# A change to a kernel

A Trainium2 kernel in raw Bass. Each change is traced through the code before it is run; then its result is given, and at the end why.

## The inputs

From the reference program:

~~~python
kernel_name = 'mk_decoder_postln_d1_seqx_r4_3c8a14'
~~~

The reference program's inputs, by name, type and shape:

~~~text
x: float32 [16, 128, 256]
ctx_1024: float32 [16, 128, 256]
L0_attn_wq: float32 [16, 256, 16]
L0_attn_bq: float32 [16, 1, 16]
L0_attn_wk: float32 [16, 256, 16]
L0_attn_bk: float32 [16, 1, 16]
L0_attn_wv: float32 [16, 256, 16]
L0_attn_bv: float32 [16, 1, 16]
L0_attn_wo: float32 [256, 256]
L0_attn_bo: float32 [256]
L0_xattn_w: float32 [256]
L0_xattn_u: float32 [256]
L0_ffn_Wg: float32 [8, 256]
L0_ffn_W1: float32 [8, 256, 1024]
L0_ffn_b1: float32 [8, 1024]
L0_ffn_W2: float32 [8, 1024, 256]
L0_ffn_b2: float32 [8, 256]
~~~

## The kernel

This version passes the check below. Parts that the changes do not touch are left out, as marked.

~~~python
from contextlib import ExitStack
import concourse.bass as bass
from concourse import mybir
F32 = mybir.dt.float32
F32R = mybir.dt.float32r
F16 = mybir.dt.float16
BF16 = mybir.dt.bfloat16
ALU = mybir.AluOpType
ACT = mybir.ActivationFunctionType
AX_X = mybir.AxisListType.X
P = 128
EPS = 1e-5
def decoder_layer(nc, x, ctx_in, wq, wk, wv, wo, cols, bv, bo, wg, w1, b1, w2, b2, out):
    B, S, D = x.shape
    E, _, F = w1.shape
    H = 16
    DH = D // H
    C = D // P
    HC = H // C
    HQ = HC // 2
    FC = F // P
    G = FC // 2
    PAIR = 2
    NPAIR = B // PAIR
    TOK = PAIR * S
    BOTH = 2 * TOK
    VW = DH + 1
    QUADS = PAIR * C * 2
    UNITS = PAIR * C
    SLOTS = 2 * G
    RING = 4
    PW = C * F // G
    assert S == P and C == 2 and DH == 16 and BOTH == 512 and NPAIR * PAIR == B
    assert SLOTS * E > ROUTE_STEP[-1] and E % 2 == 0
    with ExitStack() as ctx:
        def sb(name, shape, dt=F32):
            return ctx.enter_context(nc.sbuf_tensor(name, shape, dt))
        def sem(name):
            return ctx.enter_context(nc.semaphore(name))
        ident = sb("ident", [P, P])
        head_mask = sb("head_mask", [P, HC])
# ... lines 42 to 45 left out
        bqk = sb("bqk", [P, 2, C])
# ... lines 47 to 67 left out
        q_hi = sb("q_hi", [P, C, PAIR * S], F32R)
        q_lo = sb("q_lo", [P, C, PAIR * S], F32R)
        k_both = sb("k_both", [P, 2, C, PAIR * S])
        k_hi = sb("k_hi", [P, C, PAIR * S], F32R)
        kd = sb("kd", [P, 2, PAIR, HC, S], F32R)
# ... lines 73 to 76 left out
        neg_max = sb("neg_max", [P, QUADS, HQ])
        probs = sb("probs", [P, 2, 2, HQ, S])
# ... lines 79 to 115 left out
        h_hi = sb("h_hi", [P, G, BOTH], F32R)
        h_lo = sb("h_lo", [P, G, BOTH], F32R)
# ... lines 118 to 127 left out
        up_ps = [ctx.enter_context(nc.psum_tensor(f"up_ps{i}", [P, BOTH], F32)) for i in range(2)]
        down_ps = [ctx.enter_context(nc.psum_tensor(f"down_ps{i}", [P, 512], F32)) for i in range(2)]
        bank = [ctx.enter_context(nc.psum_tensor(f"bank{i}", [P, 512], F32)) for i in range(4)]
        def group(w, g):
            return w.rearrange("p (c f) -> p c f", c=C)[:, :, g * F // G:(g + 1) * F // G]
        def by_chunk(t):
            return t[:].rearrange("p (c n) -> p c n", c=C)
        def by_head(t):
            return t[:].rearrange("p (h t) -> p h t", h=HQ)
        def by_tile(t):
            return t[:].rearrange("p (j d) -> p j d", j=PAIR)
        def by_cjt(t):
            return t[:].rearrange("p (c j t) -> p c j t", c=C, j=PAIR)
        consts_loaded = sem("consts_loaded")
        masks_made = sem("masks_made")
        proj_loaded = sem("proj_loaded")
        proj_hi_ready = sem("proj_hi_ready")
# ... lines 145 to 152 left out
        xt_ready = sem("xt_ready")
        q_ps = sem("q_ps")
        k_ps = sem("k_ps")
        v_ps = sem("v_ps")
        q_hi_ready = sem("q_hi_ready")
        q_ready = sem("q_ready")
        k_hi_ready = sem("k_hi_ready")
        k_rest_ready = sem("k_rest_ready")
        kd_ready = sem("kd_ready")
        v_step = sem("v_step")
        scores_ps = sem("scores_ps")
        max_ready = sem("max_ready")
        shifted = sem("shifted")
        probs_ready = sem("probs_ready")
        pt_ps = sem("pt_ps")
        pt_hi_ready = sem("pt_hi_ready")
        pt_ready = sem("pt_ready")
        pv_ps = sem("pv_ps")
        inv_ready = sem("inv_ready")
        att_ready = sem("att_ready")
        att_t_ps = sem("att_t_ps")
        att_hi_ready = sem("att_hi_ready")
# ... lines 175 to 222 left out
        up_done = sem("up_done")
        gelu_done = sem("gelu_done")
        h_hi_ready = sem("h_hi_ready")
        h_ready = sem("h_ready")
        down_done = sem("down_done")
        added = sem("added")
        CONSTS = 8
        def first(p):
            return isinstance(p, int) and p == 0
        block = ctx.enter_context(nc.Block())
        @block.sync
        def _(sp):
            def load_pair(p):
                sp.wait_ge(xt_ps, p)
                sp.wait_ge(x_bo_ready, p)
                sp.dma_start(x_in[:], x[bass.ds(PAIR * p, PAIR)].rearrange("j s d -> s j d")).then_inc(x_loaded, 16)
                sp.wait_ge(ctx_t_ps, p)
                sp.dma_start(ctx_sb[:], ctx_in[bass.ds(PAIR * p, PAIR)].rearrange("j s d -> s j d")).then_inc(ctx_loaded, 16)
            def load_w1(e, n, parity, reused=True):
                if reused:
                    sp.wait_ge(w1_ready, G * (n - 1))
                w = w1[e] if isinstance(e, int) else w1[bass.ds(e, 1)].rearrange("a r f -> (a r) f")
                sp.dma_start(w1_raw[:, parity].rearrange("p (c f) -> p c f", c=C), w.rearrange("(c p) f -> p c f", p=P))\
                    .then_inc(w1_loaded[parity], 16)
            def load_w2(e, n, parity, reused=True):
                if reused:
                    sp.wait_ge(w2_ready, G * (n - 1))
                w = w2[e] if isinstance(e, int) else w2[bass.ds(e, 1)].rearrange("a r d -> (a r) d")
                sp.dma_start(w2_raw[:, parity].rearrange("p (c d) -> p c d", c=FC), w.rearrange("(c p) d -> p c d", p=P))\
                    .then_inc(w2_loaded[parity], 16)
            def store(b):
                sp.wait_ge(out_ready, b + 1)
                sp.dma_start(out[bass.ds(PAIR * b, PAIR)].rearrange("j s d -> s j d"), acc[:]).then_inc(stored, 16)
                sp.wait_ge(stored, 16 * (b + 1))
                sp.sem_inc(acc_free, 1)
            sp.sem_inc(acc_free, 1)
            sp.dma_start(x_in[:], x[0:PAIR].rearrange("j s d -> s j d")).then_inc(x_loaded, 16)
            for i, w in enumerate((wq, wk, wv, wo)):
                sp.dma_start(projections[:, i], w.rearrange("(c p) d -> p c d", p=P)).then_inc(proj_loaded, 16)
            sp.dma_start(bqk[:], cols[:, 0:2, :]).then_inc(consts_loaded, 16)
            sp.dma_start(wu[:], cols[:, 2:4, :]).then_inc(consts_loaded, 16)
            sp.dma_start(bv_all[:], bv.rearrange("(a d) -> a d", a=1).to_broadcast([P, D])).then_inc(consts_loaded, 16)
            sp.dma_start(bo_all[:], bo.rearrange("(a d) -> a d", a=1).to_broadcast([P, D])).then_inc(consts_loaded, 16)
            for c in range(C):
                sp.dma_start(wg_raw[:, c, :], wg[c]).then_inc(consts_loaded, 16)
            sp.dma_start(b1_all[:], b1).then_inc(consts_loaded, 16)
            sp.dma_start(b2_raw[:], b2).then_inc(consts_loaded, 16)
            sp.dma_start(ctx_sb[:], ctx_in[0:PAIR].rearrange("j s d -> s j d")).then_inc(ctx_loaded, 16)
            load_w1(0, 0, 0, reused=False)
            load_w2(0, 0, 0, reused=False)
            load_w1(1, 1, 1, reused=False)
            sp.wait_ge(proj_ready, 4)
            load_w2(1, 1, 1, reused=False)
            load_pair(1)
            def load_weights(b):
                for e in range(E):
                    load_w1((e + 2) % E, b * E + (e + 2), e % 2)
                    load_w2((e + 2) % E, b * E + (e + 2), e % 2)
            with sp.Fori(0, NPAIR - 2) as b:
                load_weights(b)
                load_pair(b + 2)
                store(b)
            load_weights(NPAIR - 2)
            store(NPAIR - 2)
            with sp.Fori(0, E // 2 - 1) as k:
                for j in range(2):
                    load_w1(k * 2 + (j + 2), k * 2 + ((NPAIR - 1) * E + j + 2), j)
                    load_w2(k * 2 + (j + 2), k * 2 + ((NPAIR - 1) * E + j + 2), j)
            store(NPAIR - 1)
        @block.tensor
        def _(pe):
            def product(ps, hi, lo, rhs_hi, rhs_lo, first=True, last=True):
                nc.tensor.matmul(ps, hi, rhs_hi, start=first, stop=False)
                nc.tensor.matmul(ps, hi, rhs_lo, start=False, stop=False)
                return nc.tensor.matmul(ps, lo, rhs_hi, start=False, stop=last)
            def project(ps, which, c):
                for kc in range(C):
                    cols = slice(c * P, (c + 1) * P)
                    mm = product(ps, proj_hi[:, which, kc, cols], proj_lo[:, which, kc, cols],
                                 xt_hi[:, kc, :], xt_lo[:, kc, :], kc == 0, kc == C - 1)
                return mm
            def project_rows(ps, which, j):
                for kc in range(C):
                    rows = slice(j * S, (j + 1) * S)
                    mm = product(ps, xt_hi[:, kc, rows], xt_lo[:, kc, rows],
                                 proj_hi[:, which, kc, :], proj_lo[:, which, kc, :], kc == 0, kc == C - 1)
                return mm
            def turn(dst, src):
                for c in range(C):
                    for j in range(PAIR):
                        mm = nc.tensor.transpose(dst[:, c, j * S:(j + 1) * S], src[:, j, c * P:(c + 1) * P], ident[:])
                return mm
            def scores(p, u):
                c, j = divmod(u, PAIR)
                if j == 0:
                    pe.wait_ge(kd_ready, C * p + (c + 1))
                rows = slice(j * S, (j + 1) * S)
                if u == 2:
                    pe.wait_ge(att_ready, UNITS * p + 2)
                for i in range(2):
                    if u % 2:
                        pe.wait_ge(shifted, QUADS * p + (2 * u - 1 + i))
                    heads = slice(i * HQ, (i + 1) * HQ)
                    product(by_head(bank[i]), q_hi[:, c, rows], q_lo[:, c, rows],
                            kd[:, 0, j, heads, :], kd[:, 1, j, heads, :]).then_inc(scores_ps, 1)
            def turn_probs(p, u):
                if u == 0 and not first(p):
                    pe.wait_ge(x2_ready, p)
                for i in range(2):
                    g = 2 * u + i
                    pe.wait_ge(probs_ready, QUADS * p + (g + 1))
                    for h in range(HQ):
                        mm = nc.tensor.transpose(by_head(bank[2 + i])[:, h, :], probs[:, u % 2, i, h, :], ident[:])
                    mm.then_inc(pt_ps, 1)
            def weigh_values(p, u):
                c, j = divmod(u, PAIR)
                if u == 0:
                    pe.wait_ge(v_step, 5 * (p + 1))
                if u % 2 == 0:
                    pe.wait_ge(shifted, QUADS * p + (2 * u + 4))
                for i in range(2):
                    pe.wait_ge(pt_ready, QUADS * p + (2 * u + i + 1))
                    for h in range(HQ):
                        slot = i * HQ + h
                        ps = bank[u % 2][:, slot * VW:(slot + 1) * VW]
                        head = c * HC + i * HQ + h
                        hi, lo = pt_hi[:, i, h, :], pt_lo[:, i, h, :]
                        nc.tensor.matmul(ps, hi, v_hi[:, j, head, :], start=True, stop=False)
                        nc.tensor.matmul(ps, hi, v_mid[:, j, head, :], start=False, stop=False)
                        nc.tensor.matmul(ps, hi, v_lo[:, j, head, :], start=False, stop=False)
# ... lines 353 to 355 left out
            def attend(p, s):
                if s == X_STEP:
                    pe.wait_ge(x_loaded, 16 * (p + 1))
                    turn(by_chunk(bank[0]), x_in).then_inc(xt_ps, 1)
                if s == QK_STEP:
                    if first(p):
                        pe.wait_ge(proj_ready, 2)
                    else:
                        pe.wait_ge(ctx_t_ready, p)
                    pe.wait_ge(xt_ready, p + 1)
                    project(by_chunk(bank[1])[:, 0, :], 0, 0)
                    project(by_chunk(bank[1])[:, 1, :], 0, 1).then_inc(q_ps, 1)
                    project(by_chunk(bank[2])[:, 0, :], 1, 0)
                    project(by_chunk(bank[2])[:, 1, :], 1, 1).then_inc(k_ps, 1)
                if s == V_STEP:
                    if first(p):
                        pe.wait_ge(proj_ready, 4)
                    else:
                        pe.wait_ge(x2_biased, p)
                    project_rows(by_tile(bank[3])[:, 0, :], 2, 0)
                    project_rows(by_tile(bank[3])[:, 1, :], 2, 1).then_inc(v_ps, 1)
                if s == SCORE_STEP[0]:
                    pe.wait_ge(q_ready, p + 1)
                    if not first(p):
                        pe.wait_ge(exps_ready, p)
                for u in range(UNITS):
                    if s == SCORE_STEP[u]:
                        scores(p, u)
                    if s == TURN_STEP[u]:
                        turn_probs(p, u)
                    if s == VALUE_STEP[u]:
                        weigh_values(p, u)
                if s == ATT_STEP:
                    pe.wait_ge(att_ready, UNITS * (p + 1))
                    turn(by_chunk(bank[2]), att).then_inc(att_t_ps, 1)
                if s == WO_STEP:
                    pe.wait_ge(att_t_ready, p + 1)
                    project_rows(by_tile(bank[3])[:, 0, :], 3, 0)
                    project_rows(by_tile(bank[3])[:, 1, :], 3, 1).then_inc(wo_ps, 1)
                if s == CTX_STEP:
                    pe.wait_ge(ctx_loaded, 16 * (p + 1))
                    turn(by_chunk(bank[1]), ctx_sb).then_inc(ctx_t_ps, 1)
                if s == Y1_STEP:
                    pe.wait_ge(y1_ready, p + 1)
                    turn(by_chunk(bank[0]), y1).then_inc(y1t_ps, 1)
                if s == BACK_STEP:
                    pe.wait_ge(mix_ready, p + 1)
                    for j in range(PAIR):
                        for c in range(C):
                            mm = nc.tensor.transpose(by_tile(bank[2])[:, j, c * P:(c + 1) * P], mix[:, c, j, :], ident[:])
                    mm.then_inc(x2_ps, 1)
            def route(b, part):
                if part == 0:
                    pe.wait_ge(x2_ready, b + 1)
                    for c in range(C):
                        for t in range(PAIR):
                            mm = nc.tensor.transpose(bank[c][:, t * S:(t + 1) * S], x2[:, t, c * P:(c + 1) * P], ident[:])
                        mm.then_inc(x2t_ps, 1)
                if part == 1:
                    if first(b):
                        pe.wait_ge(dve_setup, DVE_SETUP)
                    pe.wait_ge(x2t_ready, C * (b + 1))
                    for kc in range(C):
                        mm = product(bank[2][:, 0:TOK], wg_hi[:, kc, :], wg_lo[:, kc, :],
                                     next_hi[:, kc, :], next_lo[:, kc, :], kc == 0, kc == C - 1)
                    mm.then_inc(logits_t_ps, 1)
                if part == 2:
                    pe.wait_ge(logits_t_ready, b + 1)
                    for t in range(PAIR):
                        mm = nc.tensor.transpose(bank[3][:, t * P:(t + 1) * P], logits_t[:, t * S:(t + 1) * S], ident[:])
                    mm.then_inc(logits_ps, 1)
                if part == 4:
                    pe.wait_ge(gate_ready, b + 1)
                    for t in range(PAIR):
                        mm = nc.tensor.transpose(bank[2][0:E, t * S:(t + 1) * S], next_gate[:, t, :], ident[:])
                    mm.then_inc(gate_t_ps, 1)
                if part == 5:
                    pe.wait_ge(gate_t_ready, b + 1)
                    for t in range(PAIR):
                        rows = slice(t * S, (t + 1) * S)
                        mm = product(by_tile(bank[3])[:, t, :], gt_hi[:, rows], gt_lo[:, rows], b2_hi[:], b2_lo[:])
                    mm.then_inc(b2_ps, 1)
# ... lines 438 to 447 left out
            def down(n, g):
                pe.wait_ge(w2_ready, G * n + (g + 1))
                pe.wait_ge(h_ready, G * n + (g + 1))
                for k in range(2):
                    c = 2 * g + k
                    for t in range(PAIR):
                        cols = slice(k * TOK + t * S, k * TOK + (t + 1) * S)
                        mm = product(down_ps[t][:, 0:D], h_hi[:, g, cols], h_lo[:, g, cols],
                                     w2h[:, c, :], w2l[:, c, :], c == 0, c == FC - 1)
                        if c == FC - 1:
                            mm.then_inc(down_done, 1)
            def expert(n, g):
                if g < G:
                    up(n, g)
                else:
                    down(n, g - G)
            pe.wait_ge(masks_made, MASKS)
            for s in ALL_STEPS:
                attend(0, s)
                if s in ROUTE_STEP:
                    route(0, ROUTE_STEP.index(s))
            with pe.Fori(0, NPAIR - 1) as b:
                pe.wait_ge(x2t_moved, b * 2 + 2)
                for e in range(E):
                    for g in range(SLOTS):
                        s = e * SLOTS + g
                        expert(b * E + e, g)
# ... lines 475 to 485 left out
                for g in range(SLOTS):
                    expert(e + (NPAIR - 1) * E, g)
        @block.scalar
        def _(act):
            def attend(p, s):
                if s == X_STEP:
                    act.wait_ge(xt_ps, p + 1)
                    nc.scalar.activation(xt_hi[:], by_chunk(bank[0]), ACT.Copy).then_inc(xt_hi_ready, 1)
                if s == QK_STEP:
                    act.wait_ge(q_ps, p + 1)
                    for dst in (q_all, q_hi):
                        for c in range(C):
                            a = nc.scalar.activation(dst[:, c, :], by_chunk(bank[1])[:, c, :], ACT.Identity,
                                                     bias=bq_scaled[:, c:c + 1], scale=DH ** -0.5)
                    a.then_inc(q_hi_ready, 1)
                    act.wait_ge(k_ps, p + 1)
                    for dst in (k_both[:, 0], k_hi):
                        for c in range(C):
                            a = nc.scalar.activation(dst[:, c, :], by_chunk(bank[2])[:, c, :], ACT.Identity,
                                                     bias=bqk[:, 1, c:c + 1])
                    a.then_inc(k_hi_ready, 1)
                for u in range(UNITS):
                    if s == EXP_STEP[u]:
                        for i in range(2):
                            act.wait_ge(shifted, QUADS * p + (2 * u + i + 1))
                            nc.scalar.activation(probs[:, u % 2, i], probs[:, u % 2, i], ACT.Exp).then_inc(probs_ready, 1)
                    if s == TURN_STEP[u]:
                        for i in range(2):
                            g = 2 * u + i
                            act.wait_ge(pt_ps, QUADS * p + (g + 1))
                            if u > 0:
                                act.wait_ge(pv_ps, QUADS * p + (g - 1))
                            nc.scalar.activation(pt_hi[:, i], by_head(bank[2 + i]), ACT.Copy).then_inc(pt_hi_ready, 1)
                if s == ATT_STEP:
                    act.wait_ge(att_t_ps, p + 1)
                    nc.scalar.activation(xt_hi[:], by_chunk(bank[2]), ACT.Copy).then_inc(att_hi_ready, 1)
                if s == CTX_STEP:
                    act.wait_ge(ctx_t_ps, p + 1)
                    nc.scalar.activation(ctx_t[:], by_cjt(bank[1]), ACT.Copy).then_inc(ctx_t_ready, 1)
                if s == XEXP_STEP:
                    act.wait_ge(y1t_ps, p + 1)
                    k = by_cjt(bank[0])
                    nc.scalar.activation(exp_k[:], k, ACT.Exp)
                    nc.scalar.activation(inc_b[:, :, :, 2:S], k[:, :, :, 1:S - 1], ACT.Exp, scale=-1.0)
                    for c in range(C):
                        nc.scalar.activation(exp_uk[:, c], k[:, c], ACT.Exp, bias=wu[:, 1, c:c + 1])
                    a = nc.scalar.activation(y1t[:], k, ACT.Copy)
                    a.then_inc(exps_ready, 1)
            def route(b, part):
                if part == 0:
                    for c in range(C):
                        act.wait_ge(x2t_ps, C * b + (c + 1))
                        nc.scalar.activation(next_hi[:, c, :], bank[c][:, 0:TOK], ACT.Copy).then_inc(x2t_hi_ready, 1)
                if part == 1:
                    act.wait_ge(logits_t_ps, b + 1)
                    nc.scalar.activation(logits_t, bank[2][:, 0:TOK], ACT.Copy).then_inc(logits_t_ready, 1)
                if part == 3:
                    act.wait_ge(route_step, 4 * b + 2)
                    nc.scalar.activation(route_exps[:], logits[:], ACT.Exp).then_inc(route_exp, 1)
                if part == 4:
                    act.wait_ge(gate_t_ps, b + 1)
                    nc.scalar.activation(gt_hi, bank[2][0:E, 0:TOK], ACT.Copy).then_inc(gate_hi_ready, 1)
            def hidden_hi(n, g):
                act.wait_ge(gelu_done, G * n + (g + 1))
                nc.scalar.activation(h_hi[:, g, :], h_all[:, g, :], ACT.Copy).then_inc(h_hi_ready, 1)
            def hidden(n, e, g):
                act.wait_ge(up_done, G * n + (g + 1))
                for k in range(2):
                    bias = (b1_all[:, e * FC + 2 * g + k:e * FC + 2 * g + k + 1] if isinstance(e, int)
# ... lines 555 to 562 left out
            def move():
                nc.scalar.activation(x2t_hi[:], next_hi[:].bitcast(F32), ACT.Copy).then_inc(x2t_moved, 1)
            def split_projection(i):
                nc.scalar.activation(proj_hi[:, i], projections[:, i], ACT.Copy).then_inc(proj_hi_ready, 1)
            act.wait_ge(proj_loaded, 16 * 4)
            split_projection(0)
            split_projection(1)
            attend(0, X_STEP)
            split_projection(2)
            split_projection(3)
            act.wait_ge(consts_loaded, 16 * CONSTS)
            nc.scalar.activation(bq_scaled[:], bqk[:, 0, :], ACT.Copy, scale=DH ** -0.5).then_inc(act_setup, 1)
            nc.scalar.activation(b2_hi[:], b2_raw[:], ACT.Copy).then_inc(act_setup, 1)
            act.wait_ge(dve_setup, 1)
            nc.scalar.activation(wg_hi[:, :, 0:E], wg_raw[:], ACT.Copy).then_inc(act_setup, 1)
            act.wait_ge(act_setup, 3)
            for s in ALL_STEPS[X_STEP + 1:]:
                attend(0, s)
                if s == V_STEP:
                    nc.scalar.activation(decay[:, 0, :], wu[:, 0, :], ACT.Exp, scale=-1.0)
                    nc.scalar.activation(decay[:, 1, :], wu[:, 0, :], ACT.Exp).then_inc(decay_ready, 1)
                if s in ROUTE_STEP:
                    route(0, ROUTE_STEP.index(s))
                if s == MOVE_STEP:
                    move()
            with act.Fori(0, NPAIR - 1) as b:
                for e in range(E):
                    for g in range(SLOTS):
# ... lines 591 to 609 left out
        def _(dve):
            def low(dst, src, hi):
                return nc.vector.tensor_tensor(dst, src, hi.bitcast(F32), ALU.subtract)
            def moments_of(src, which, step, base):
# ... lines 614 to 621 left out
                i.then_inc(step, 1)
            def norm(src, dst, which, rstd_done, base):
                dve.wait_ge(rstd_done, base + 1)
                for j in range(len(src)):
                    i = nc.vector.tensor_scalar(dst[j], src[j], moments[:, which, j, 0:1], rstd[:, which, j:j + 1],
                                                ALU.subtract, ALU.mult)
                return i
            def diagonal(p, c, part):
                if c == 0 and part == 0:
                    dve.wait_ge(k_rest_ready, p + 1)
                if c > 0 and part == 0:
                    dve.wait_ge(scores_ps, QUADS * p + 2 * PAIR * c)
                for h in (2 * part, 2 * part + 1):
                    i = nc.vector.tensor_scalar(kd[:, :, :, h, :], k_both[:, :, c, :].rearrange("p a (j t) -> p a j t", j=PAIR),
                                                head_mask[:, h:h + 1], None, ALU.mult)
                if h == HC - 1:
                    i.then_inc(kd_ready, 1)
            def heads(t):
                return t[:].rearrange("p j (h e) -> p j h e", h=H)
            def attend(p, s):
                if s == X_STEP:
                    dve.wait_ge(xt_hi_ready, p + 1)
                    low(xt_lo[:], by_chunk(bank[0]), xt_hi[:]).then_inc(xt_ready, 1)
                if s == QK_STEP + 1:
                    dve.wait_ge(q_hi_ready, p + 1)
                    low(q_lo[:], q_all[:], q_hi[:]).then_inc(q_ready, 1)
                    dve.wait_ge(k_hi_ready, p + 1)
                    low(k_both[:, 1], k_both[:, 0], k_hi[:]).then_inc(k_rest_ready, 1)
                if s == V_STEP:
                    dve.wait_ge(v_ps, p + 1)
                    for j in range(PAIR):
                        i = nc.vector.tensor_tensor(v_all[:, j], by_tile(bank[3])[:, j], bv_all[:], ALU.add)
                    i.then_inc(v_step, 1)
                if s == VSPLIT_STEP:
                    dve.wait_ge(v_step, 5 * p + 1)
                    nc.vector.tensor_copy(v_hi[:, :, :, 0:DH], heads(v_all)).then_inc(v_step, 1)
                    dve.wait_ge(v_step, 5 * p + 2)
                    nc.vector.tensor_tensor(heads(v_all), heads(v_all), v_hi[:, :, :, 0:DH], ALU.subtract).then_inc(v_step, 1)
                    dve.wait_ge(v_step, 5 * p + 3)
                    nc.vector.tensor_copy(v_mid[:, :, :, 0:DH], heads(v_all)).then_inc(v_step, 1)
                    dve.wait_ge(v_step, 5 * p + 4)
                    nc.vector.tensor_tensor(v_lo[:, :, :, 0:DH], heads(v_all), v_mid[:, :, :, 0:DH], ALU.subtract).then_inc(v_step, 1)
                for c in range(C):
                    for part in range(HC // 2):
                        if s == DIAGONAL_STEP[c][part]:
                            diagonal(p, c, part)
                for u in range(UNITS):
                    c, j = divmod(u, PAIR)
                    if s == SCORE_STEP[u]:
                        for i in range(2):
                            g = 2 * u + i
                            dve.wait_ge(scores_ps, QUADS * p + (g + 1))
                            nc.vector.tensor_reduce(neg_max[:, g, :], by_head(bank[i]), AX_X, ALU.max,
                                                    negate=True).then_inc(max_ready, 1)
                        for i in range(2):
                            g = 2 * u + i
                            dve.wait_ge(max_ready, QUADS * p + (g + 1))
                            if u >= 2:
                                dve.wait_ge(pt_ps, QUADS * p + (g - 3))
                            nc.vector.tensor_tensor(probs[:, u % 2, i], by_head(bank[i]),
                                                    neg_max[:, g, :].rearrange("p (h a) -> p h a", a=1).to_broadcast([P, HQ, S]),
                                                    ALU.add).then_inc(shifted, 1)
                    if s == TURN_STEP[u]:
                        for i in range(2):
                            g = 2 * u + i
                            dve.wait_ge(pt_hi_ready, QUADS * p + (g + 1))
                            nc.vector.tensor_tensor(pt_lo[:, i], by_head(bank[2 + i]), pt_hi[:, i], ALU.subtract)\
                                .then_inc(pt_ready, 1)
                    if s == VALUE_STEP[u]:
                        dve.wait_ge(pv_ps, QUADS * p + (2 * u + 2))
                        rows = bank[u % 2][:, 0:HC * VW].rearrange("p (h e) -> p h e", h=HC)
                        nc.vector.reciprocal(inv_sum[:, u, :], rows[:, :, DH]).then_inc(inv_ready, 1)
                        dve.wait_ge(inv_ready, UNITS * p + (u + 1))
                        nc.vector.tensor_tensor(att[:, j, c * P:(c + 1) * P].rearrange("p (h e) -> p h e", h=HC), rows[:, :, 0:DH],
                                                inv_sum[:, u, :].rearrange("p (h a) -> p h a", a=1).to_broadcast([P, HC, DH]),
                                                ALU.mult).then_inc(att_ready, 1)
                if s == ATT_STEP:
                    dve.wait_ge(att_hi_ready, p + 1)
                    low(xt_lo[:], by_chunk(bank[2]), xt_hi[:]).then_inc(att_t_ready, 1)
                if s == WO_STEP:
                    dve.wait_ge(wo_ps, p + 1)
# ... lines 703 to 740 left out
            def over_experts(v):
                return v[:].rearrange("p (t a) -> p t a", a=1).to_broadcast([P, PAIR, E])
            def route(b, part):
                if part == 0:
                    for c in range(C):
                        dve.wait_ge(x2t_hi_ready, C * b + (c + 1))
                        low(next_lo[:, c, :], bank[c][:, 0:TOK], next_hi[:, c, :]).then_inc(x2t_ready, 1)
                if part == 2:
                    dve.wait_ge(logits_ps, b + 1)
                    lg = bank[3][:, 0:PAIR * P].rearrange("p (t e) -> p t e", t=PAIR)[:, :, 0:E]
                    nc.vector.tensor_reduce(route_max[:], lg, AX_X, ALU.max, negate=True).then_inc(route_step, 1)
                    dve.wait_ge(route_step, 4 * b + 1)
                    nc.vector.tensor_tensor(logits[:], lg, over_experts(route_max), ALU.add).then_inc(route_step, 1)
                if part == 3:
                    dve.wait_ge(route_exp, b + 1)
                    nc.vector.tensor_reduce(route_sum[:], route_exps[:], AX_X, ALU.add).then_inc(route_step, 1)
                    dve.wait_ge(route_step, 4 * b + 3)
                    nc.vector.reciprocal(route_inv[:], route_sum[:]).then_inc(route_step, 1)
                    dve.wait_ge(route_step, 4 * b + 4)
                    nc.vector.tensor_tensor(next_gate[:], route_exps[:], over_experts(route_inv), ALU.mult).then_inc(gate_ready, 1)
                if part == 4:
                    dve.wait_ge(gate_hi_ready, b + 1)
                    low(gt_lo, bank[2][0:E, 0:TOK], gt_hi).then_inc(gate_t_ready, 1)
                if part == 5:
                    dve.wait_ge(b2_ps, b + 1)
                    nc.vector.tensor_tensor(x2[:], by_tile(bank[3]), x2[:], ALU.add).then_inc(x2_biased, 1)
            def take_gates(b):
                dve.wait_ge(gate_ready, b + 1)
                nc.vector.tensor_copy(gate[:], next_gate[:]).then_inc(gates_taken, 1)
            def hidden_lo(n, g):
                dve.wait_ge(h_hi_ready, G * n + (g + 1))
                low(h_lo[:, g, :], h_all[:, g, :], h_hi[:, g, :]).then_inc(h_ready, 1)
            def add_expert(n, e, first=False):
                for t in range(PAIR):
                    dve.wait_ge(down_done, PAIR * n + (t + 1))
                    weight = gate[:, t, e:e + 1] if isinstance(e, int) else gate[:, t, bass.ds(e, 1)]
                    nc.vector.scalar_tensor_tensor(out=acc[:, t, :], in0=down_ps[t][:, 0:D], scalar=weight,
                                                   in1=x2[:, t, :] if first else acc[:, t, :],
                                                   op0=ALU.mult, op1=ALU.add).then_inc(added, 1)
            def split_w2(n, parity, half):
                dve.wait_ge(w2_loaded[parity], 16 * (half + 1))
                for g in range(G):
                    cols = slice(g * PW, (g + 1) * PW)
                    nc.vector.tensor_copy(w2_hi[:, cols], w2_raw[:, parity, cols]).then_inc(w2_hi_ready, 1)
            def split_w1(n, parity, half, groups):
                if 0 in groups:
                    dve.wait_ge(w1_loaded[parity], 16 * (half + 1))
                for g in groups:
                    nc.vector.tensor_copy(group(w1_hi[:], g), group(w1_raw[:, parity], g)).then_inc(w1_hi_ready, 1)
            def expert(n, e, g, parity, half, start=False, last=False):
                if 0 < g < G:
                    hidden_lo(n, g - 1)
                if g == G - 1:
                    hidden_lo(n, g)
                if g in W1_GROUPS and not last:
                    split_w1(n + 1, 1 - parity, half + parity, W1_GROUPS[g])
                if g == SLOTS - 1:
                    add_expert(n, e, start)
                    if not last:
                        split_w2(n + 1, 1 - parity, half + parity)
            def move():
                nc.vector.tensor_copy(x2t_lo[:], next_lo[:].bitcast(F32)).then_inc(x2t_moved, 1)
            def finish(b, part):
                tiles = [acc[:, t] for t in range(PAIR)]
                if part == 0:
                    dve.wait_ge(added, PAIR * E * (b + 1))
                    moments_of(tiles, 2, ln3_step, b)
                else:
                    norm(tiles, tiles, 2, ln3_rstd, b).then_inc(out_ready, 1)
            def split_projection(i):
                dve.wait_ge(proj_hi_ready, i + 1)
                low(proj_lo[:, i], projections[:, i], proj_hi[:, i]).then_inc(proj_ready, 1)
            nc.vector.memset(wg_hi[:].bitcast(F32), 0.0)
            nc.vector.memset(spare[:], 0.0)
# ... lines 815 to 822 left out
            nc.vector.tensor_tensor_scan(ramp[:], ones[:], ones[:], 0.0, ALU.mult, ALU.add).then_inc(dve_setup, 1)
            dve.wait_ge(dve_setup, 3)
            nc.vector.tensor_scalar(ramp[:], ramp[:], -2.0, 0.0, ALU.add, ALU.max)
            split_projection(0)
            split_projection(1)
            attend(0, X_STEP)
            split_projection(2)
            split_projection(3)
            dve.wait_ge(masks_made, MASKS)
            for s in ALL_STEPS[X_STEP + 1:]:
                attend(0, s)
                if s == WO_STEP:
                    split_w1(0, 0, 0, range(G))
                if s == REC_STEP[-1]:
                    split_w2(0, 0, 0)
                if s == V_STEP:
                    dve.wait_ge(act_setup, 3)
                    low(wg_lo[:, :, 0:E], wg_raw[:], wg_hi[:, :, 0:E])
                    low(b2_lo[:], b2_raw[:], b2_hi[:]).then_inc(dve_setup, 1)
                if s == ATT_STEP:
                    dve.wait_ge(decay_ready, 1)
                    for i in range(2):
                        for c in range(C):
                            a = nc.vector.tensor_scalar(decay_row[:, i, c, :], ones[:], decay[:, i, c:c + 1], None, ALU.mult)
                    a.then_inc(dve_setup, 1)
                    dve.wait_ge(dve_setup, DVE_SETUP)
                if s in ROUTE_STEP:
                    route(0, ROUTE_STEP.index(s))
                if s == MOVE_STEP:
                    move()
            take_gates(0)
# ... lines 854 to 891 left out
        def _(pool):
# ... lines 893 to 899 left out
            def attend(p, s):
                if s == X_STEP:
                    pool.wait_ge(x_loaded, 16 * (p + 1))
                    if not first(p):
                        pool.wait_ge(y1_sum, p)
                    for j in range(PAIR):
                        i = nc.gpsimd.tensor_tensor(x_bo[:, j], x_in[:, j], bo_all[:], ALU.add)
                    i.then_inc(x_bo_ready, 1)
                if s == WO_STEP:
                    root(0, PAIR, ln1_step, ln1_eps, ln1_rstd, p)
                if s == MIX_A_STEP:
                    pool.wait_ge(xa_step, 6 * p + 2)
                    pool.wait_ge(exps_ready, p + 1)
                    nc.gpsimd.tensor_tensor(y1t[:], y1t[:], scan_a[:], ALU.add).then_inc(mix_a_ready, 1)
                if s == BACK_STEP:
                    root(1, PAIR, ln2_step, ln2_eps, ln2_rstd, p)
            def split_w2(n, g, parity):
                pool.wait_ge(w2_hi_ready, G * n + (g + 1))
                cols = slice(g * PW, (g + 1) * PW)
                nc.gpsimd.tensor_tensor(w2_lo[:, cols], w2_raw[:, parity, cols], w2_hi[:, cols].bitcast(F32),
                                        ALU.subtract).then_inc(w2_ready, 1)
            def split_w1(n, g, parity):
                pool.wait_ge(w1_hi_ready, G * n + (g + 1))
                nc.gpsimd.tensor_tensor(group(w1_lo[:], g), group(w1_raw[:, parity], g), group(w1_hi[:], g).bitcast(F32),
                                        ALU.subtract).then_inc(w1_ready, 1)
            def expert(n, g, parity, last=False):
                if g < G - 1:
                    split_w2(n, g + 1, parity)
                elif g < SLOTS - 1 and not last:
                    split_w1(n + 1, g - (G - 1), 1 - parity)
                elif g == SLOTS - 1 and not last:
                    split_w2(n + 1, 0, 1 - parity)
            def finish(b):
                root(2, PAIR, ln3_step, ln3_eps, ln3_rstd, b)
            nc.gpsimd.memset(ident[:], 0.0).then_inc(masks_made, 1)
            nc.gpsimd.memset(head_mask[:], 1.0).then_inc(masks_made, 1)
            nc.gpsimd.memset(power[:], -0.5)
            nc.gpsimd.memset(eps_row[:], EPS).then_inc(masks_made, 1)
            pool.wait_ge(masks_made, 3)
            nc.gpsimd.affine_select(out=ident[:], in_=ident[:], compare_op=ALU.not_equal, fill=1.0,
                                    base=0, pattern=[[-1, P]], channel_multiplier=1).then_inc(masks_made, 1)
            nc.gpsimd.affine_select(out=head_mask[:], in_=head_mask[:], compare_op=ALU.is_ge, fill=0.0,
                                    base=0, pattern=[[-DH, HC]], channel_multiplier=1).then_inc(masks_made, 1)
            pool.wait_ge(masks_made, 5)
            nc.gpsimd.affine_select(out=head_mask[:], in_=head_mask[:], compare_op=ALU.is_ge, fill=0.0,
                                    base=DH - 1, pattern=[[DH, HC]], channel_multiplier=-1).then_inc(masks_made, 1)
            pool.wait_ge(consts_loaded, 16 * CONSTS)
            attend(0, X_STEP)
            for s in ALL_STEPS[X_STEP + 1:]:
                attend(0, s)
                if s == WO_STEP:
                    for g in range(G):
                        split_w1(0, g, 0)
            split_w2(0, 0, 0)
            with pool.Fori(0, NPAIR - 1) as b:
                for e in range(E):
                    for g in range(SLOTS):
                        attend(b + 1, e * SLOTS + g)
                        expert(b * E + e, g, e % 2)
                finish(b)
            first_n = (NPAIR - 1) * E
            for g in range(SLOTS):
                expert(first_n, g, 0)
            with pool.Fori(0, E // 2 - 1) as k:
                for j in range(1, 3):
                    for g in range(SLOTS):
                        expert(k * 2 + (first_n + j), g, j % 2)
            for g in range(SLOTS):
                expert(NPAIR * E - 1, g, 1, last=True)
            finish(NPAIR - 1)
X_STEP, QK_STEP, V_STEP, VSPLIT_STEP = 1, 3, 5, 13
SCORE_STEP = [8, 10, 24, 26]
EXP_STEP = [12, 13, 28, 29]
TURN_STEP = [14, 17, 30, 32]
VALUE_STEP = [16, 19, 31, 34]
ATT_STEP, CTX_STEP, WO_STEP, NORM1_STEP, Y1_STEP = 36, 37, 38, 40, 42
XEXP_STEP, MIX_A_STEP, BACK_STEP, NORM2_STEP = 44, 51, 53, 55
DIAGONAL_STEP = [[4, 5, 5, 6], [19, 20, 21, 22]]
REC_STEP = [48, 49, 50, 52]
ROUTE_STEP = [57, 59, 60, 61]
GATE_STEP = [0, 2]
W1_GROUPS = {2: [0], 3: [1], 4: [2, 3]}
MOVE_STEP = 61
ALL_STEPS = range(64)
MASKS = 6
DVE_SETUP = 5
def kernel(**inputs):
    import numpy as _np
    import concourse.bacc as _bacc
    from concourse.bass_utils import run_bass_kernel_spmd as _run
    a = {k.replace("L0_", ""): _np.asarray(v) for k, v in inputs.items()}
    D = a["x"].shape[2]
    E, F = a["ffn_b1"].shape
    by_in = lambda w: w.transpose(1, 0, 2).reshape(D, D)
    laid = {
        "x": a["x"], "ctx": a["ctx_1024"],
        "wq": by_in(a["attn_wq"]), "wk": by_in(a["attn_wk"]), "wv": by_in(a["attn_wv"]), "wo": a["attn_wo"].T,
        "cols": _np.stack([a[k].reshape(D // 128, 128).T for k in ("attn_bq", "attn_bk", "xattn_w", "xattn_u")], axis=1),
        "bv": a["attn_bv"].reshape(D), "bo": a["attn_bo"],
        "wg": a["ffn_Wg"].T.reshape(D // 128, 128, E),
        "w1": a["ffn_W1"],
        "b1": a["ffn_b1"].reshape(E, F // 128, 128).transpose(2, 0, 1).reshape(128, E * F // 128),
        "w2": a["ffn_W2"], "b2": a["ffn_b2"],
    }
    nc = _bacc.Bacc("TRN2", target_bir_lowering=False, num_devices=1)
    arrays, args = {}, []
    for name, v in laid.items():
        arrays[f"in_{name}_dram"] = _np.ascontiguousarray(v)
        args.append(nc.dram_tensor(f"in_{name}_dram", v.shape, mybir.dt.from_np(v.dtype), kind="ExternalInput").ap())
    out = nc.dram_tensor("out_dram", a["x"].shape, F32, kind="ExternalOutput").ap()
    decoder_layer(nc, *args, out)
    return _run(nc, [arrays], core_ids=[0]).results[0]["out_dram"]
~~~

## The check

Each version is built for the chip and then run in the instruction-level simulator with its race detector on. The run must end, and the outputs must be finite and agree with the reference within bounds. A version can fail by a data race, a semaphore race, a deadlock, NaN or inf, wrong values, a read of memory that it has not written, or a refusal by the build. The simulator fills memory that was never written with NaN and refuses most reads of bytes that still belong to an earlier tile. The race detector takes semaphore waits and drains, with what follows from them, as order. Queue order serves between TensorE's matmuls and transposes, except in the row-tile case below; on another engine it does not order a compute instruction's write after an earlier compute instruction's read, whatever the distance. It also counts as data races, when nothing orders them, two engines on one PSUM bank and 32-partition quadrant, reads included; two matmuls from different row tiles of one tiling mode into one bank and quadrant; and two Pool instructions in which different Q7 cores both read or both write the same 16 partitions, the cores being counted from each operand's start partition. A wait on an engine's compute instruction covers its earlier compute instructions. Most reads of SBUF or PSUM bytes last written under another tensor's name are refused, padding included.

## Change 1, to the kernel above

~~~diff
--- before.py
+++ after.py
@@ -159,6 +159,7 @@
         k_hi_ready = sem("k_hi_ready")
         k_rest_ready = sem("k_rest_ready")
         kd_ready = sem("kd_ready")
+        first_keys_ready = sem("first_keys_ready")
         v_step = sem("v_step")
         scores_ps = sem("scores_ps")
         max_ready = sem("max_ready")
@@ -229,6 +230,14 @@
         CONSTS = 8
         def first(p):
             return isinstance(p, int) and p == 0
+        def score_banks(p, u):
+            return (bank, up_ps, down_ps, up_ps)[u] if first(p) else bank
+        first_keys = [t[:].rearrange("p g (a t) -> p (g a) t", t=S).rearrange("p (j h) t -> p j h t", j=PAIR)
+                      for t in (h_hi, h_lo)]
+        def keys(p, c, j, heads):
+            if first(p) and c == 1:
+                return [t[:, j, heads, :] for t in first_keys]
+            return kd[:, 0, j, heads, :], kd[:, 1, j, heads, :]
         block = ctx.enter_context(nc.Block())
         @block.sync
         def _(sp):
@@ -314,17 +323,21 @@
                 return mm
             def scores(p, u):
                 c, j = divmod(u, PAIR)
-                if j == 0:
+                if first(p) and u == 2:
+                    pe.wait_ge(first_keys_ready, 1)
+                elif j == 0:
                     pe.wait_ge(kd_ready, C * p + (c + 1))
                 rows = slice(j * S, (j + 1) * S)
-                if u == 2:
+                if u == 2 and not first(p):
                     pe.wait_ge(att_ready, UNITS * p + 2)
                 for i in range(2):
-                    if u % 2:
+                    if u % 2 and not first(p):
                         pe.wait_ge(shifted, QUADS * p + (2 * u - 1 + i))
-                    heads = slice(i * HQ, (i + 1) * HQ)
-                    product(by_head(bank[i]), q_hi[:, c, rows], q_lo[:, c, rows],
-                            kd[:, 0, j, heads, :], kd[:, 1, j, heads, :]).then_inc(scores_ps, 1)
+                    if u == 3 and first(p):
+                        pe.wait_ge(shifted, 3 + i)
+                    keys_hi, keys_lo = keys(p, c, j, slice(i * HQ, (i + 1) * HQ))
+                    product(by_head(score_banks(p, u)[i]), q_hi[:, c, rows], q_lo[:, c, rows],
+                            keys_hi, keys_lo).then_inc(scores_ps, 1)
             def turn_probs(p, u):
                 if u == 0 and not first(p):
                     pe.wait_ge(x2_ready, p)
@@ -338,8 +351,12 @@
                 c, j = divmod(u, PAIR)
                 if u == 0:
                     pe.wait_ge(v_step, 5 * (p + 1))
-                if u % 2 == 0:
+                if u % 2 == 0 and not first(p):
                     pe.wait_ge(shifted, QUADS * p + (2 * u + 4))
+                if first(p) and u < 2:
+                    pe.wait_ge(shifted, 2)
+                if first(p) and u >= 2:
+                    pe.wait_ge(att_ready, u - 1)
                 for i in range(2):
                     pe.wait_ge(pt_ready, QUADS * p + (2 * u + i + 1))
                     for h in range(HQ):
@@ -363,10 +380,10 @@
                     else:
                         pe.wait_ge(ctx_t_ready, p)
                     pe.wait_ge(xt_ready, p + 1)
+                    project(by_chunk(bank[2])[:, 0, :], 1, 0)
+                    project(by_chunk(bank[2])[:, 1, :], 1, 1).then_inc(k_ps, 1)
                     project(by_chunk(bank[1])[:, 0, :], 0, 0)
                     project(by_chunk(bank[1])[:, 1, :], 0, 1).then_inc(q_ps, 1)
-                    project(by_chunk(bank[2])[:, 0, :], 1, 0)
-                    project(by_chunk(bank[2])[:, 1, :], 1, 1).then_inc(k_ps, 1)
                 if s == V_STEP:
                     if first(p):
                         pe.wait_ge(proj_ready, 4)
@@ -462,7 +479,7 @@
                 else:
                     down(n, g - G)
             pe.wait_ge(masks_made, MASKS)
-            for s in ALL_STEPS:
+            for s in FIRST_ORDER:
                 attend(0, s)
                 if s in ROUTE_STEP:
                     route(0, ROUTE_STEP.index(s))
@@ -492,18 +509,26 @@
                     act.wait_ge(xt_ps, p + 1)
                     nc.scalar.activation(xt_hi[:], by_chunk(bank[0]), ACT.Copy).then_inc(xt_hi_ready, 1)
                 if s == QK_STEP:
+                    act.wait_ge(k_ps, p + 1)
+                    for dst in (k_both[:, 0], k_hi):
+                        for c in range(C):
+                            a = nc.scalar.activation(dst[:, c, :], by_chunk(bank[2])[:, c, :], ACT.Identity,
+                                                     bias=bqk[:, 1, c:c + 1])
+                    a.then_inc(k_hi_ready, 1)
                     act.wait_ge(q_ps, p + 1)
                     for dst in (q_all, q_hi):
                         for c in range(C):
                             a = nc.scalar.activation(dst[:, c, :], by_chunk(bank[1])[:, c, :], ACT.Identity,
                                                      bias=bq_scaled[:, c:c + 1], scale=DH ** -0.5)
                     a.then_inc(q_hi_ready, 1)
-                    act.wait_ge(k_ps, p + 1)
-                    for dst in (k_both[:, 0], k_hi):
-                        for c in range(C):
-                            a = nc.scalar.activation(dst[:, c, :], by_chunk(bank[2])[:, c, :], ACT.Identity,
-                                                     bias=bqk[:, 1, c:c + 1])
-                    a.then_inc(k_hi_ready, 1)
+                    if first(p):
+                        act.wait_ge(masks_made, MASKS)
+                        act.wait_ge(k_rest_ready, 1)
+                        for h in range(HC):
+                            for part, t in enumerate(first_keys):
+                                a = nc.scalar.activation(t[:, :, h, :], k_both[:, part, 1, :].rearrange("p (j t) -> p j t", j=PAIR),
+                                                         ACT.Copy, scale=head_mask[:, h:h + 1])
+                        a.then_inc(first_keys_ready, 1)
                 for u in range(UNITS):
                     if s == EXP_STEP[u]:
                         for i in range(2):
@@ -576,7 +601,7 @@
             act.wait_ge(dve_setup, 1)
             nc.scalar.activation(wg_hi[:, :, 0:E], wg_raw[:], ACT.Copy).then_inc(act_setup, 1)
             act.wait_ge(act_setup, 3)
-            for s in ALL_STEPS[X_STEP + 1:]:
+            for s in FIRST_ORDER[1:]:
                 attend(0, s)
                 if s == V_STEP:
                     nc.scalar.activation(decay[:, 0, :], wu[:, 0, :], ACT.Exp, scale=-1.0)
@@ -643,10 +668,14 @@
                     dve.wait_ge(xt_hi_ready, p + 1)
                     low(xt_lo[:], by_chunk(bank[0]), xt_hi[:]).then_inc(xt_ready, 1)
                 if s == QK_STEP + 1:
+                    dve.wait_ge(k_hi_ready, p + 1)
+                    low(k_both[:, 1], k_both[:, 0], k_hi[:]).then_inc(k_rest_ready, 1)
                     dve.wait_ge(q_hi_ready, p + 1)
                     low(q_lo[:], q_all[:], q_hi[:]).then_inc(q_ready, 1)
-                    dve.wait_ge(k_hi_ready, p + 1)
-                    low(k_both[:, 1], k_both[:, 0], k_hi[:]).then_inc(k_rest_ready, 1)
+                for c in range(C):
+                    for part in range(HC // 2):
+                        if s == DIAGONAL_STEP[c][part] and not (first(p) and c == 1):
+                            diagonal(p, c, part)
                 if s == V_STEP:
                     dve.wait_ge(v_ps, p + 1)
                     for j in range(PAIR):
@@ -661,24 +690,20 @@
                     nc.vector.tensor_copy(v_mid[:, :, :, 0:DH], heads(v_all)).then_inc(v_step, 1)
                     dve.wait_ge(v_step, 5 * p + 4)
                     nc.vector.tensor_tensor(v_lo[:, :, :, 0:DH], heads(v_all), v_mid[:, :, :, 0:DH], ALU.subtract).then_inc(v_step, 1)
-                for c in range(C):
-                    for part in range(HC // 2):
-                        if s == DIAGONAL_STEP[c][part]:
-                            diagonal(p, c, part)
                 for u in range(UNITS):
                     c, j = divmod(u, PAIR)
                     if s == SCORE_STEP[u]:
                         for i in range(2):
                             g = 2 * u + i
                             dve.wait_ge(scores_ps, QUADS * p + (g + 1))
-                            nc.vector.tensor_reduce(neg_max[:, g, :], by_head(bank[i]), AX_X, ALU.max,
+                            nc.vector.tensor_reduce(neg_max[:, g, :], by_head(score_banks(p, u)[i]), AX_X, ALU.max,
                                                     negate=True).then_inc(max_ready, 1)
                         for i in range(2):
                             g = 2 * u + i
                             dve.wait_ge(max_ready, QUADS * p + (g + 1))
                             if u >= 2:
                                 dve.wait_ge(pt_ps, QUADS * p + (g - 3))
-                            nc.vector.tensor_tensor(probs[:, u % 2, i], by_head(bank[i]),
+                            nc.vector.tensor_tensor(probs[:, u % 2, i], by_head(score_banks(p, u)[i]),
                                                     neg_max[:, g, :].rearrange("p (h a) -> p h a", a=1).to_broadcast([P, HQ, S]),
                                                     ALU.add).then_inc(shifted, 1)
                     if s == TURN_STEP[u]:
@@ -829,13 +854,12 @@
             split_projection(2)
             split_projection(3)
             dve.wait_ge(masks_made, MASKS)
-            for s in ALL_STEPS[X_STEP + 1:]:
+            for s in FIRST_ORDER[1:]:
                 attend(0, s)
-                if s == WO_STEP:
+                if s == Y1_STEP:
                     split_w1(0, 0, 0, range(G))
-                if s == REC_STEP[-1]:
                     split_w2(0, 0, 0)
-                if s == V_STEP:
+                if s == CTX_STEP:
                     dve.wait_ge(act_setup, 3)
                     low(wg_lo[:, :, 0:E], wg_raw[:], wg_hi[:, :, 0:E])
                     low(b2_lo[:], b2_raw[:], b2_hi[:]).then_inc(dve_setup, 1)
@@ -945,7 +969,7 @@
                                     base=DH - 1, pattern=[[DH, HC]], channel_multiplier=-1).then_inc(masks_made, 1)
             pool.wait_ge(consts_loaded, 16 * CONSTS)
             attend(0, X_STEP)
-            for s in ALL_STEPS[X_STEP + 1:]:
+            for s in FIRST_ORDER[1:]:
                 attend(0, s)
                 if s == WO_STEP:
                     for g in range(G):
@@ -967,20 +991,23 @@
             for g in range(SLOTS):
                 expert(NPAIR * E - 1, g, 1, last=True)
             finish(NPAIR - 1)
-X_STEP, QK_STEP, V_STEP, VSPLIT_STEP = 1, 3, 5, 13
+X_STEP, QK_STEP, V_STEP, VSPLIT_STEP = 1, 3, 5, 11
 SCORE_STEP = [8, 10, 24, 26]
 EXP_STEP = [12, 13, 28, 29]
 TURN_STEP = [14, 17, 30, 32]
 VALUE_STEP = [16, 19, 31, 34]
 ATT_STEP, CTX_STEP, WO_STEP, NORM1_STEP, Y1_STEP = 36, 37, 38, 40, 42
 XEXP_STEP, MIX_A_STEP, BACK_STEP, NORM2_STEP = 44, 51, 53, 55
-DIAGONAL_STEP = [[4, 5, 5, 6], [19, 20, 21, 22]]
+DIAGONAL_STEP = [[4, 4, 5, 5], [19, 20, 21, 22]]
 REC_STEP = [48, 49, 50, 52]
 ROUTE_STEP = [57, 59, 60, 61]
 GATE_STEP = [0, 2]
 W1_GROUPS = {2: [0], 3: [1], 4: [2, 3]}
 MOVE_STEP = 61
-ALL_STEPS = range(64)
+FIRST_ORDER = ([X_STEP, QK_STEP, QK_STEP + 1, V_STEP, SCORE_STEP[0], SCORE_STEP[1], EXP_STEP[0], EXP_STEP[1],
+                VSPLIT_STEP, TURN_STEP[0], VALUE_STEP[0], SCORE_STEP[2], EXP_STEP[2], TURN_STEP[1], VALUE_STEP[1],
+                SCORE_STEP[3], EXP_STEP[3], TURN_STEP[2], VALUE_STEP[2], TURN_STEP[3], VALUE_STEP[3]]
+               + list(range(ATT_STEP, MOVE_STEP + 1)))
 MASKS = 6
 DVE_SETUP = 5
 def kernel(**inputs):
~~~

### Trace

1. The hunks in order.
   - New semaphore `first_keys_ready`.
   - `score_banks(p, u)` gives `bank, up_ps, down_ps, up_ps` for u = 0..3 when `first(p)`, and `bank` otherwise. `first_keys` views `h_hi` and `h_lo` as [P, 2, 8, 128]. `keys` selects them for pair 0, c = 1.
   - PE `scores`: the waits on `kd_ready`, `att_ready` and `shifted` change for pair 0.
   - PE `weigh_values`: the bank-reuse waits change for pair 0.
   - PE `QK_STEP`: the k projection (bank 2) now goes before q (bank 1).
   - PE prologue: iterates `FIRST_ORDER`.
   - ACT `QK_STEP`: k before q, then 32 masked copies into `h_hi`/`h_lo`. The ACT prologue order changes.
   - DVE: k low before q low. `diagonal` moves ahead of V and is skipped for pair 0, c = 1. Scores are read from `score_banks`.
   - DVE prologue: the first `split_w1` and `split_w2` move to `Y1_STEP`. The `wg_lo`/`b2_lo` block moves from `V_STEP` to `CTX_STEP`.
   - Pool prologue: iterates `FIRST_ORDER`.
   - Constants: `VSPLIT_STEP` 13 to 11, `DIAGONAL_STEP[0]` [4,5,5,6] to [4,4,5,5], and `FIRST_ORDER`.

2. Key view shapes. `W1_GROUPS` names groups 0..3 and `w1_ready` counts G, so G = 4. BOTH = 512 with t = 128 gives a = 4, and g·a = 16 = PAIR·HC. Each head slice is [P, 4, 128], or 512 columns, which matches one fp32 bank. Both tensors are F32R, the dtype of `kd`.

3. Who writes these keys before PE reads them? ACT waits `masks_made` 6 and `k_rest_ready` 1, and then writes all eight h for both parts. `k_rest_ready` follows DVE's `wait_ge(k_hi_ready, 1)`, so ACT's own writes of `k_both[:, 0]` have also completed. The last copy increments `first_keys_ready`, and `if first(p) and u == 2: pe.wait_ge(first_keys_ready, 1)` orders PE after it. `head_mask` is [P, 8], so `head_mask[:, h:h + 1]` is a legal per-partition scale. The ACT wait cannot block DVE, which does k low before q low.

4. Pair 0 PSUM reuse.
   - u = 0 uses bank 0 and bank 1. Their former readers are covered by `xt_ready` and `q_ready`.
   - u = 1 uses `up_ps` and u = 2 uses `down_ps`, both fresh.
   - u = 3 uses `up_ps[i]` again, after `shifted` 3 + i. The u = 1 subtraction with g = 2 + i increments to exactly 3 + i, and the earlier reduces on DVE are covered with it.
   - `weigh_values` u = 0 and 1 overwrite bank 0 and bank 1 after `shifted` 2, which is u = 0's second subtraction. u = 2 waits `att_ready` 1 and u = 3 waits `att_ready` 2, the last readers of those two banks. These reuses are closed.

5. Does the reordered pair 0 attention cycle? PE runs scores 0 and 1, turn 0, value 0, scores 2, turn 1, value 1, scores 3. DVE runs scores 0 and 1, v split, turn 0, value 0, scores 2, turn 1, value 1, scores 3. At scores 2, DVE needs `pt_ps` 1 and 2, which PE's turn 0 gives. ACT's exp 2 needs `shifted` 5 and 6, and nothing on that path waits for ACT's turn 1. At scores 3, DVE needs `pt_ps` 3 and 4, from PE's turn 1. The rest follows in line up to step 34, so no cycle arises there. The unseen lines of `weigh_values` carry `pv_ps`.

6. The DVE setup block is next. How many `dve_setup` increments exist when `ATT_STEP` waits? After the scan's increment DVE has `dve.wait_ge(dve_setup, 3)`, and the ramp instruction that follows has none. The two later increments are on `low(b2_lo...)` and on the last `decay_row` instruction. 3 + 2 = 5 = `DVE_SETUP`, which fits the constant. Before the change the first came at step 5 and the second at 36, so the wait at 36 was met.

7. After the change, `if s == CTX_STEP:` holds the `b2_lo` increment, and `CTX_STEP` is 37. `FIRST_ORDER` ends in `range(36, 62)`, so 36 is visited first. At s = 36 DVE issues the decay rows and the semaphore becomes 3 + 1 = 4. It then executes `dve.wait_ge(dve_setup, DVE_SETUP)`, a wait for 5. The only remaining printed increment is DVE's own, one loop trip later, behind this wait. DVE therefore never advances.

8. Could an unseen increment supply the fifth? Lines 815 to 822 are left out. If they held one more than the wait for 3 names, step 7 alone would not block. The constants speak against that, since 5 is the exact sum, but a second place is worth tracing.

9. `kd_ready` across pairs. `diagonal` increments it once for each (p, c), at h = 7. `not (first(p) and c == 1)` drops pair 0's second increment, so pair 0 leaves 1 where it formerly left 2. In pair 1 the c = 0 diagonal at step 5 makes it 2. PE at `SCORE_STEP[0]` with u = 0 takes `elif j == 0: pe.wait_ge(kd_ready, C * p + (c + 1))`, which is 2·1 + 1 = 3.

10. Who can give the third increment? Pair 1's c = 1 diagonal, at DVE steps 19 to 22, and it waits `scores_ps` 8 + 4 = 12. Before that, DVE at step 8 waits `scores_ps` 9. Pair 0 gave 8, and the ninth comes from the very PE matmul that is held. PE waits on DVE and DVE on PE. Pair 1 exists, because the prologue has `load_pair(1)`. This stop holds whatever the `dve_setup` lines contain.

11. Remaining places. `split_w1` and `split_w2` at `Y1_STEP` write `w1_hi` and `w2_hi` for Pool's ordered `split_w1(0, g, 0)` and `split_w2(0, 0, 0)`. Pool reaches its w1 split at step 38 and waits for `w1_hi_ready` from DVE's step 42. NORM1 at 40 may need Pool's `root`, issued in `attend(0, WO_STEP)` ahead of the split; `root` needs only the unseen `ln1_step`. For `y1_ready` the deciding lines are left out. The new `h_hi`/`h_lo` contents are later overwritten only after `up_done`, hence after PE's scores.

12. Weighing. The pair 0 bank and key sharing is ordered. Two waits lack increments. The first met is DVE at `ATT_STEP`, waiting for 5 with 4 present. Should that one be supplied by an unseen line, pair 1 stops on `kd_ready` 3 with 2 present. Neither depends on timing, so the run is expected to stop with engines waiting for ever.

Verdict before the run: it deadlocks (chance of passing: 2 in 100).

### Result

The version deadlocked.

~~~text
DeadlockException: Deadlock detected!
simulate(): machine quiescent with 45 timeline(s) still parked — deadlock:
  core 0 I-2305: parked on SemWait { wait: SyncWait { sync_type: semaphore, id: 145, ant_name: Some("y1t_ps"), wait_mode: sem_ge_imm, wait_value: Some(1), wait_reg: None }, receive_overhead_ns: 8 }
  core 0 I-2921: parked on SemWait { wait: SyncWait { sync_type: semaphore, id: 106, ant_name: Some("dve_setup"), wait_mode: sem_ge_imm, wait_value: Some(5), wait_reg: None }, receive_overhead_ns: 11 }
  core 0 I-3779: parked on SemWait { wait: SyncWait { sync_type: semaphore, id: 139, ant_name: Some("ln1_step"), wait_mode: sem_ge_imm, wait_value: Some(2), wait_reg: None }, receive_overhead_ns: 35 }
[cut]
~~~

## Trying a fix

Step 7 found it: DVE's `dve_setup` wait for 5 stays parked; the `y1t_ps` and `ln1_step` waits likely follow. Moving the block to `CTX_STEP` withholds the fifth increment. Step 9's `kd_ready` wait needs pair 0's missing increment discounted as well.

~~~diff
--- before.py
+++ after.py
@@ -327,5 +327,5 @@
                     pe.wait_ge(first_keys_ready, 1)
                 elif j == 0:
-                    pe.wait_ge(kd_ready, C * p + (c + 1))
+                    pe.wait_ge(kd_ready, C * p + (c + int(first(p))))
                 rows = slice(j * S, (j + 1) * S)
                 if u == 2 and not first(p):
@@ -860,5 +860,5 @@
                     split_w1(0, 0, 0, range(G))
                     split_w2(0, 0, 0)
-                if s == CTX_STEP:
+                if s == ATT_STEP:
                     dve.wait_ge(act_setup, 3)
                     low(wg_lo[:, :, 0:E], wg_raw[:], wg_hi[:, :, 0:E])
~~~

At `ATT_STEP` the `b2_lo` increment now precedes the decay rows, so `dve_setup` reaches 5 before the wait. `kd_ready` targets become 1 in pair 0, then 2 and 3 in pair 1, matching the diagonals issued. The deferral and the borrowed banks stay. The remaining risk is a race or a stop in left-out lines that the deadlock hid, such as storage shared with `wg_raw` or the first use of `up_ps`; the printed orders look closed. Chance of passing: 83 in 100.

The patched version passed the check.

The pass confirms the two hunks together; no run tested either alone, and the patched version was not run on a chip. The second hunk cures the order on DVE's queue, giving up one step of the deferral, from `CTX_STEP` to `ATT_STEP`. The first makes PE's `kd_ready` targets match the increments issued, and adds no order beyond that. The borrowed banks and keys stay. The forecast's worry about storage shared with `wg_raw` was a guess at left-out lines.

## Why change 1 failed

The deciding rule comes from the code: an engine cannot pass a wait whose missing increment stands behind it on its own queue. In the original kernel `V_STEP` (5) protected the wait. For `kd_ready`, a pass that drops an increment lowers each later target by one, to `C * p + c`. A chip would hang too, since the count stays short on any timing; the Trainium skill's page on debugging hangs names unsatisfiable semaphore waits as a cause.

The trace in hindsight. Step 7 decided it, and the message shows that very wait parked.

Step 1 is false in "32 masked copies into `h_hi`/`h_lo`": `HC` is 16 // 2 = 8 and there are two parts, so 16 copies. Nothing rested on it.

The result settles step 8's doubt whether left-out lines supply a fifth increment: they do not. Steps 9 and 10 recount correctly. That second fault was not reached in the failing run, and the patched version does not have it. Step 11's remarks on `ln1_step` and `y1_ready` rested on left-out lines; the wait on `ln1_step` is likely parked downstream of the stop.

To carry over. When an increment is moved to a later step, or one trip's increment is dropped for a special first pass, recount every absolute wait on that semaphore in queue order, in the first pass and in the next trip.
